# A change to a kernel

A Trainium2 kernel in Tile for eight cores. Each change is traced through the code before it is run; then its result is given, and at the end why.

## The inputs

From the reference program:

~~~python
kernel_name = 'mk_adj_preln_d4_adj_r2_ac5eaf'
~~~

The reference program's inputs, by name, type and shape, before any split over the cores:

~~~text
x: bfloat16 [128, 128, 128]
adj: bfloat16 [128, 128]
L0_gnn_Wg0: bfloat16 [128, 128]
L0_gnn_bg0: bfloat16 [128]
L0_gnn_Wg1: bfloat16 [128, 128]
L0_gnn_bg1: bfloat16 [128]
L0_gnn_Wih: bfloat16 [4, 512, 128]
L0_gnn_Whh: bfloat16 [4, 512, 128]
L0_gnn_bih: bfloat16 [4, 512]
L0_gnn_bhh: bfloat16 [4, 512]
L1_gnn_W1: bfloat16 [128, 128]
L1_gnn_b1: bfloat16 [128]
L1_gnn_W2: bfloat16 [128, 128]
L1_gnn_b2: bfloat16 [128]
L2_gnn_W1: bfloat16 [256, 128]
L2_gnn_b1: bfloat16 [256]
L2_gnn_g1: bfloat16 [256]
L2_gnn_be1: bfloat16 [256]
L2_gnn_W2: bfloat16 [128, 256]
L2_gnn_b2: bfloat16 [128]
L2_gnn_g2: bfloat16 [128]
L2_gnn_be2: bfloat16 [128]
L3_gnn_W1: bfloat16 [128, 256]
L3_gnn_W2: bfloat16 [256, 512]
L3_gnn_W3: bfloat16 [512, 128]
~~~

## The kernel

This version passes the check below. Parts that the changes do not touch are left out, as marked.

~~~python
import numpy as np
from concourse import mybir
F32=mybir.dt.float32; BF16=mybir.dt.bfloat16; I32=mybir.dt.int32
A=mybir.AluOpType; AF=mybir.ActivationFunctionType; AX=mybir.AxisListType
N=128
SC=4.0
F=64
J=16
LAG=2
SHAPES={"cols":([N,64],F32),"lam":([N,F],F32),"SG":([N,64],F32),"e":([N,N+1],F32),"IE":([N,2,N],F32),"BM":([N,2,N],F32),
    "PH":([N,16,2,18],F32),"ST":([N,2,8,2],F32),"Ncf":([N,F],F32),"Nc":([N,F+1],BF16),"iotab":([N,N],BF16),
    "Xn":([N,64],F32),"RS":([N,64],F32),"half":([N,8],F32),
    "lf_W0":([1,2,16],F32),"lf_W1":([1,2,16],F32),"lf_TH":([1,2,16],F32),"lf_FL":([1,1],F32)}
class Eig:
    def __init__(s, tc, pool, psum, adj):
        nc=s.nc=tc.nc; s.tc=tc; s.pool=pool; s.psum=psum
        s.held={}
        def T(n,sh=[N,N],d=F32):
            if n in s.held: return s.held[n]
            t=s.pool.tile(sh,d,name=n)
            return t
        s.T=T
        s.I=T("I"); s.shift=T("shift"); s.iota=T("iota"); s.pts=T("pts",[N,F])
        s.adjb=T("adjb",[N,N],BF16)
        nc.sync.dma_start(s.adjb[:],adj[:,:])
        pl=nc.gpsimd; v=nc.vector
        s.fz=T("fz",[N,512],BF16); v.memset(s.fz[:],0.0)
        rel=T("rel"); fl=dict(allow_small_or_imprecise_dtypes=True)
        pl.iota(rel[:],[[1,N]],base=0,channel_multiplier=-1,**fl)
        v.tensor_scalar(s.I[:],rel[:],0.0,None,A.is_equal)
        s.Ib=T("Ib",[N,N],BF16); v.tensor_scalar(s.Ib[:],rel[:],0.0,None,A.is_equal)
        pl.iota(s.pts[:],[[1,F]],base=0,channel_multiplier=F,**fl)
        pl.iota(s.iota[:],[[1,N]],base=0,channel_multiplier=0,**fl)
        s.pix=T("pix",[N,2]); pl.iota(s.pix[:],[[0,2]],base=0,channel_multiplier=1,**fl)
        v.tensor_scalar(s.shift[:],rel[:],1.0,None,A.is_equal)
    def filler(s,n):
        ft=s.P('fil')
        for a in n: s.mm(ft[:,0:a],s.Ib[:],s.fz[:,0:a])
    def hold(s,names):
        for n in names:
            sh,d=SHAPES.get(n,([N,N],F32)); s.held[n]=s.pool.tile(sh,d,name=n)
    def P(s,tag,n=N):
        return s.psum.tile([N,512],F32,name=tag,tag=tag)
    def mm(s,out,l,r,start=True,stop=True): s.nc.tensor.matmul(out,l,r,start=start,stop=stop)
    def bc(s,ap): return ap.broadcast_to([N,N])
    def setup(s):
        nc=s.nc; v=nc.vector; T=s.T
        s.a=T("a"); v.tensor_copy(s.a[:],s.adjb[:])
        s.filler([512]*9)
        pt=s.P("psA"); nc.tensor.transpose(pt[:,0:N],s.a[:],s.I[:])
        s.filler([512]*5)
        s.at=T("at"); v.tensor_copy(s.at[:],pt[:,0:N])
        c=s.c=T("cols",[N,64]); v.memset(c[:],0.0)
        v.reduce_sum(c[:,0:1],s.a[:],axis=AX.X); v.reduce_sum(c[:,1:2],s.at[:],axis=AX.X)
        jk=s.jk=T("jk")
        v.scalar_tensor_tensor(jk[:],s.a[:],1.0,s.I[:],A.mult,A.mult,accum_out=c[:,2:3])
        deg=c[:,3:4]
        v.tensor_tensor(deg,c[:,0:1],c[:,1:2],A.add); v.tensor_tensor(deg,deg,c[:,2:3],A.subtract)
        v.tensor_scalar(c[:,4:5],deg,1e-30,None,A.max)
        nc.scalar.activation(c[:,5:6],c[:,4:5],AF.Sqrt)
        v.reciprocal(c[:,6:7],c[:,5:6])
        v.tensor_tensor(c[:,9:10],c[:,6:7],c[:,6:7],A.mult); v.tensor_scalar(c[:,9:10],c[:,9:10],c[:,4:5],-0.5,A.mult,A.mult)
        v.scalar_tensor_tensor(c[:,6:7],c[:,9:10],1.5,c[:,6:7],A.add,A.mult)
        v.tensor_scalar(c[:,7:8],deg,0.0,None,A.is_gt)
        di=c[:,8:9]; v.tensor_tensor(di,c[:,6:7],c[:,7:8],A.mult)
        ps=s.P("psB"); s.mm(ps[:,0:N],s.bc(di),s.I[:])
        t=T("As");
        v.tensor_tensor(t[:],s.a[:],s.at[:],A.add)
        v.tensor_scalar(jk[:],s.I[:],deg,2.0,A.mult,A.mult)
        v.tensor_tensor(t[:],jk[:],t[:],A.subtract)
        v.tensor_scalar(t[:],t[:],di,0.5*SC,A.mult,A.mult)
        v.tensor_tensor(t[:],t[:],ps[:,0:N],A.mult)
        v.scalar_tensor_tensor(t[:],s.I[:],-SC,t[:],A.mult,A.add)
        s.As=t
        v.tensor_reduce(c[:,10:11],t[:],AX.X,A.add,apply_absolute_value=True)
        v.scalar_tensor_tensor(jk[:],t[:],1.0,s.I[:],A.mult,A.mult,accum_out=c[:,11:12])
        v.tensor_reduce(c[:,12:13],c[:,11:12],AX.X,A.add,apply_absolute_value=True)
        v.tensor_tensor(c[:,12:13],c[:,10:11],c[:,12:13],A.subtract)
        v.tensor_tensor(c[:,13:14],c[:,11:12],c[:,12:13],A.add)
        v.tensor_tensor(c[:,14:15],c[:,11:12],c[:,12:13],A.subtract)
        ps=s.P("psC"); s.mm(ps[:,0:N],s.bc(c[:,13:14]),s.I[:]); s.mm(ps[:,N:2*N],s.bc(c[:,14:15]),s.I[:])
        v.tensor_reduce(c[:,15:16],ps[:,0:N],AX.X,A.max)
        v.tensor_reduce(c[:,16:17],ps[:,N:2*N],AX.X,A.min)
        v.tensor_tensor(c[:,17:18],c[:,15:16],c[:,16:17],A.subtract)
        v.tensor_scalar(c[:,18:19],c[:,17:18],1.002/(N*F),None,A.mult)
        s.h=c[:,18:19]
        v.tensor_scalar(c[:,19:20],c[:,17:18],-0.001,None,A.mult)
        v.tensor_tensor(c[:,20:21],c[:,16:17],c[:,19:20],A.add); s.lo=c[:,20:21]
        s.lam=T("lam",[N,F]); v.tensor_scalar(s.lam[:],s.pts[:],s.h,s.lo,A.mult,A.add)
    def lanczos(s, steps=N, sturm=True, burst=8, fill=((512,),(512,),(512,),(512,),(512,),(512,))):
        nc=s.nc; v=nc.vector; T=s.T; tc=s.tc; ac=nc.scalar; pl=nc.gpsimd
        X=s.X=T("X"); R=s.R=T("R"); N2=s.N2=T("N2"); ng=s.ng=T("gam"); e2=s.e2=T("e2"); s.ne2=T("ne2")
        BT=[T("BT"),T("BT2")]; jk=T("lsm",[N,64])
        An=T("An"); pl.tensor_scalar(An[:],s.As[:],-1.0,0.0,A.mult,A.add)
        v.tensor_copy(X[:,0:1],s.I[:,0:1]); v.tensor_copy(BT[0][:],s.As[:]); pl.tensor_copy(BT[1][:],s.As[:])
        Ib=s.Ib; fz=s.fz
        v.memset(e2[:,0:1],0.0)
        ft=s.P('fil')
        def filler(n):
            for a in n: s.mm(ft[:,0:a],Ib[:],fz[:,0:a])
        if sturm:
            p=[T("pst%d"%i,[N,F]) for i in range(3)]
            sgn=[T("sgn%d"%i,[N,9*F],BF16) for i in range(2)]
            pl.memset(sgn[0][:,0:F],1.0)
            pl.memset(p[2][:],0.0); pl.memset(p[0][:],1.0)
            psc=T("psc",[N,F]); psc2=T("psc2",[N,F])
            v1=[T("v1%d"%i,[N,F]) for i in range(2)]; us=[T("u%d"%i,[N,F]) for i in range(2)]; prod=T("prod",[N,8*F],BF16)
            cnt=s.P("x5"); s.cntps=cnt
        def st_u(k):
            pk=p[k%3]
            if k%32==0 and k>0:
                pm=p[(k+2)%3]
                v.tensor_tensor(pm[:],pm[:],psc2[:],A.mult)
                v.tensor_tensor(pk[:],pk[:],psc2[:],A.mult)
            v.scalar_tensor_tensor(us[k%2][:],s.lam[:],ng[:,k:k+1],pk[:],A.add,A.mult)
            if k>0: ac.activation(v1[k%2][:],p[(k+2)%3][:],AF.Copy,scale=e2[:,k:k+1])
        def st_p(k):
            pk=p[k%3]; pn=p[(k+1)%3]; u=us[k%2]
            if k>0: v.tensor_tensor(pn[:],u[:],v1[k%2][:],A.subtract)
            else: v.tensor_copy(pn[:],u[:])
            ch=k//8; sl=k%8; sg=sgn[ch%2]; so=sgn[(ch+1)%2]
            ac.activation(sg[:,(sl+1)*F:(sl+2)*F],pn[:],AF.Sign)
            if sl==7:
                if k<N-1: ac.activation(so[:,0:F],pn[:],AF.Sign)
            m=k%32
            if m==28: v.scalar_tensor_tensor(psc[:],pn[:],-1.0,pn[:],A.mult,A.max)
            elif m==29: v.scalar_tensor_tensor(psc[:],pn[:],-1.0,psc[:],A.mult,A.max)
            elif m==30:
                v.tensor_tensor(psc[:],psc[:],pk[:],A.max)
                v.tensor_scalar(psc2[:].bitcast(I32),psc[:].bitcast(I32),0x7F800000,0x7F800000,A.bitwise_and,A.bitwise_xor)
        def st_c(k):
            ch=k//8; sg=sgn[ch%2]
            (v if ch==15 else pl).tensor_tensor(prod[:],sg[:,0:8*F],sg[:,F:9*F],A.mult)
        def st_m(k):
            ch=k//8
            for j in range(8): s.mm(cnt[:,0:F],Ib[:],prod[:,j*F:(j+1)*F],start=(ch==0 and j==0),stop=(ch==15 and j==7))
        pend=None
        with tc.manual_schedule(engines={mybir.EngineType.PE,mybir.EngineType.DVE}):
          for k in range(0,steps,2):
            x=X[:,k:k+1]; x1=X[:,k+1:k+2]; xp=X[:,k-1:k]; r=R[:,k:k+1]; r1=R[:,k+1:k+2]; rp=R[:,k-1:k]
            o=16*((k//2)%4); w=jk[:,o:o+1]; un=jk[:,o+1:o+2]; t=jk[:,o+2:o+3]; yr=jk[:,o+3:o+4]; yr1=jk[:,o+4:o+5]; tc0=jk[:,o+5:o+6]
            last=k==steps-2; resc=k%8==0 and k>0
            pw=s.P("psC"); s.mm(pw[:,0:1],BT[0][:],x)
            if k==0: filler([512]*burst)
            pn=s.P("n0"); s.mm(pn[:,0:1],s.bc(x),x)
            filler(fill[0])
            pa=s.P("psA"); s.mm(pa[:,0:1],An[:],x)
            if pend is not None:
                v.scalar_tensor_tensor(BT[1][:],pend[0],pend[1],BT[0][:],A.mult,A.add)
            v.reciprocal(r,pn[:,0:1])
            if k>0:
                c0=e2[:,k:k+1]
                if resc:
                    v.tensor_tensor(tc0,pn[:,0:1],rp,A.mult); v.tensor_tensor(tc0,tc0,N2[:,k-2:k-1],A.mult); c0=tc0
                    pl.tensor_tensor(e2[:,k:k+1],tc0,N2[:,k-2:k-1],A.mult)
                else: v.tensor_tensor(c0,pn[:,0:1],rp,A.mult)
                v.scalar_tensor_tensor(w,xp,c0,pw[:,0:1],A.mult,A.subtract)
            else: v.tensor_scalar(w,pw[:,0:1],-1.0,None,A.mult)
            if k%8==6: ac.copy(N2[:,k:k+1],pn[:,0:1])
            ac.activation(yr,pa[:,0:1],AF.Copy,scale=r)
            pd=s.P("psD"); s.mm(pd[:,0:1],s.bc(x),w)
            if not last: filler(fill[1])
            pv=s.P("n1"); s.mm(pv[:,0:1],BT[1][:],w)
            pb=s.P("psB"); nc.tensor.transpose(pb[:,0:N],x.broadcast_to([N,N]),s.I[:])
            filler(fill[2])
            if sturm and k>=2: st_u(k-2); st_p(k-2)
            v.tensor_tensor(ng[:,k:k+1],pd[:,0:1],r,A.mult)
            v.scalar_tensor_tensor(x1,x,ng[:,k:k+1],w,A.mult,A.subtract)
            v.scalar_tensor_tensor(un,w,ng[:,k:k+1],pv[:,0:1],A.mult,A.add)
            pn1=s.P("n0"); s.mm(pn1[:,0:1],s.bc(x1),x1)
            pd1=s.P("psD"); s.mm(pd1[:,0:1],s.bc(x1),un)
            filler(fill[3])
            if not last:
                v.scalar_tensor_tensor(BT[0][:],pb[:,0:N],yr,BT[1][:],A.mult,A.add)
                pa=s.P("psA"); s.mm(pa[:,0:1],An[:],x1)
                pb=s.P("psB"); nc.tensor.transpose(pb[:,0:N],x1.broadcast_to([N,N]),s.I[:])
            if sturm and k>=10 and k%8==2: st_m(k-3)
            else: filler(fill[4])
            v.tensor_tensor(e2[:,k+1:k+2],pn1[:,0:1],r,A.mult)
            v.reciprocal(r1,pn1[:,0:1])
            v.tensor_tensor(ng[:,k+1:k+2],pd1[:,0:1],r1,A.mult)
            if not last:
                v.scalar_tensor_tensor(t,x,e2[:,k+1:k+2],un,A.mult,A.add)
                x2=X[:,k+2:k+3]
                if k%8==6:
                    v.scalar_tensor_tensor(t,x1,ng[:,k+1:k+2],t,A.mult,A.subtract)
                    v.tensor_tensor(x2,t,r,A.mult)
                else: v.scalar_tensor_tensor(x2,x1,ng[:,k+1:k+2],t,A.mult,A.subtract)
                ac.activation(yr1,pa[:,0:1],AF.Copy,scale=r1)
                pend=(pb[:,0:N],yr1)
            if sturm and k>=2:
                st_u(k-1); st_p(k-1)
                if (k-1)%8==7: st_c(k-1)
          if sturm:
            for j in (2,1): st_u(steps-j); st_p(steps-j)
            st_c(steps-1); st_m(steps-1)
            s.neg(steps); s.vprep()
          else: s.neg(steps)
    def neg(s,steps): s.nc.vector.tensor_scalar(s.ne2[:,0:steps],s.e2[:,0:steps],-1.0,None,A.mult)
    def tracker(s,lo,hi):
        nc=s.nc; v=nc.vector; T=s.T
        G=T("G"); Xn=T("Xn",[N,64]); RS=T("RS",[N,64]); trk=T("trk",[N,16*8]); half=T("half",[N,8])
        if lo==0:
            v.tensor_copy(G[:],s.I[:]); nc.gpsimd.memset(s.SG[:],0.0); nc.gpsimd.memset(half[:],0.5); v.memset(s.SG[:,0:1],1.0)
        for b in range(lo,hi,8):
            nc.gpsimd.tensor_tensor(RS[:,b:b+8],s.R[:,b:b+8],half[:],A.pow)
            nc.gpsimd.tensor_tensor(Xn[:,b:b+8],s.X[:,b:b+8],RS[:,b:b+8],A.mult)
            for kk in range(max(b,1),b+8):
                s.track(kk,Xn,G,trk)
    def track(s,k,Xn,G,trk):
        nc=s.nc; v=nc.vector
        q=Xn[:,k:k+1]; m=N-k
        pg=s.P("x5"); s.mm(pg[:,0:m],s.bc(q),G[:,k:])
        t=trk[:,16*(k%8):16*(k%8)+16]; al=pg[:,0:1]
        v.tensor_scalar(t[:,0:1],s.SG[:,k-1:k],-2e-6,None,A.mult)
        v.tensor_scalar(t[:,1:2],al,t[:,0:1],2.0,A.is_ge,A.mult)
        v.tensor_scalar(t[:,2:3],t[:,1:2],-1.0,None,A.add)
        v.tensor_scalar(s.SG[:,k:k+1],t[:,2:3],-1.0,None,A.mult)
        v.tensor_scalar(t[:,3:4],al,t[:,2:3],1.0,A.mult,A.add)
        v.reciprocal(t[:,4:5],t[:,3:4])
        v.scalar_tensor_tensor(t[:,5:6],G[:,k:k+1],t[:,2:3],q,A.mult,A.add)
        v.tensor_scalar(t[:,6:7],t[:,5:6],t[:,4:5],-1.0,A.mult,A.mult)
        v.scalar_tensor_tensor(G[:,k+1:],pg[:,1:m],t[:,6:7],G[:,k+1:],A.mult,A.add)
    def counts(s):
        s.nc.vector.tensor_copy(s.T("Ncf",[N,F])[:],s.cntps[:,0:F])
    def bprep(s):
        nc=s.nc; v=nc.vector; T=s.T
        s.Nc=T("Nc",[N,F+1],BF16); v.tensor_copy(s.Nc[:,F:F+1],s.pix[:,0:1])
        s.iotab=T("iotab",[N,N],BF16); nc.gpsimd.tensor_copy(s.iotab[:],s.iota[:])
    def bins(s):
        nc=s.nc; v=nc.vector; T=s.T; c=s.c
        nf=T("Ncf",[N,F])
        v.tensor_scalar(s.Nc[:,0:F],nf[:],0.5,64.0,A.mult,A.add)
        last=c[:,22:23]; v.tensor_scalar(last,nf[:,F-1:F],0.5,64.0,A.mult,A.add)
        ps=s.P("psA"); s.mm(ps[:,0:1],s.shift[:],last)
        G2=T("bG2",[N,N],BF16); v.tensor_scalar(G2[:],s.iotab[:],last,None,A.is_lt)
        H=T("bH",[N,N],BF16)
        v.scalar_tensor_tensor(H[:],s.iotab[:],ps[:,0:1],G2[:],A.is_ge,A.mult)
        ps=s.P("psB"); s.mm(ps[:,0:F+1],H[:],s.Nc[:])
        tmp=T("tmpF",[N,F])
        v.tensor_scalar(tmp[:],ps[:,0:F],s.pix[:,0:1],0.0,A.is_le,A.add,accum_out=c[:,31:32])
# ... lines 242 to 244 left out
    def vprep(s):
        nc=s.nc; v=nc.vector; T=s.T
        e=s.e=T("e",[N,N+1]); v.memset(e[:,0:1],1.0); v.memset(e[:,N:N+1],1.0)
        nc.scalar.activation(e[:,1:N],s.ne2[:,1:N],AF.Sqrt,scale=-1.0)
        ie=T("ie",[N,N+1]); v.reciprocal(ie[:],e[:])
        s.IE=T("IE",[N,2,N]); s.BM=T("BM",[N,2,N])
        nc.gpsimd.tensor_copy(s.IE[:,0,:],ie[:,1:N+1]); nc.gpsimd.tensor_copy(s.IE[:,1,::-1],ie[:,0:N])
        v.tensor_tensor(s.BM[:,0,:],e[:,0:N],ie[:,1:N+1],A.mult); v.memset(s.BM[:,0,0:1],0.0)
        v.tensor_tensor(s.BM[:,1,::-1],e[:,1:N+1],ie[:,0:N],A.mult); v.memset(s.BM[:,1,0:1],0.0)
        S=s.S=8; L=s.L=16
        s.PH=T("PH",[N,2*S,2,L+2]); nc.gpsimd.memset(s.PH[:,:,:,0:2],0.0)
        nc.gpsimd.memset(s.PH[:,:,0,1:2],1.0); nc.gpsimd.memset(s.PH[:,:,1,0:1],1.0)
        s.ST=T("ST",[N,2,S,2]); nc.gpsimd.memset(s.ST[:],0.0); nc.gpsimd.memset(s.ST[:,:,0,0:1],1.0)
    def vecs(s):
        nc=s.nc; v=nc.vector; T=s.T; c=s.c; S=s.S; L=s.L; PH=s.PH; ST=s.ST; e=s.e
        D=T("D"); v.tensor_scalar(D[:],s.ng[:],s.l0,None,A.add)
        C=T("C",[N,2,N])
        v.tensor_tensor(C[:,0,:],D[:],s.IE[:,0,:],A.mult); v.tensor_tensor(C[:,1,:],D[:,::-1],s.IE[:,1,:],A.mult)
        Cv=C[:].rearrange("p d (s l) -> p (d s) l",l=L); Bv=s.BM[:].rearrange("p d (s l) -> p (d s) l",l=L)
        bc2=lambda ap: ap.unsqueeze(2).broadcast_to([N,2*S,2])
        t1=T("vt1",[N,2*S,2]); t2=[T("vt2%d"%i,[N,2*S,2]) for i in range(2)]
        for i in range(L):
# ... lines 267 to 269 left out
        M=T("vM",[N,2*S,2,2]); mx=T("vmx",[N,2*S]);
        v.tensor_reduce(mx[:],PH[:,:,:,L:L+2],AX.XY,A.max,apply_absolute_value=True)
        v.reciprocal(mx[:],mx[:])
        v.tensor_tensor(M[:],PH[:,:,:,L+1:L-1:-1],mx[:].unsqueeze(2).unsqueeze(3).broadcast_to([N,2*S,2,2]),A.mult)
        Mv=M[:].rearrange("p (d s) b c -> p d s b c",d=2)
        u1=T("vu1",[N,2,2]); u2=T("vu2",[N,2,2])
        for k in range(S-1):
            v.tensor_tensor(u1[:],Mv[:,:,k,0,:],ST[:,:,k,0:1].broadcast_to([N,2,2]),A.mult)
            v.tensor_tensor(u2[:],Mv[:,:,k,1,:],ST[:,:,k,1:2].broadcast_to([N,2,2]),A.mult)
            v.tensor_tensor(ST[:,:,k+1,:],u1[:],u2[:],A.add)
        STv=ST[:].rearrange("p d s c -> p (d s) c")
        w1=T("vw1",[N,2*S,L+1]); w2=T("vw2",[N,2*S,L+1])
        v.tensor_tensor(w1[:],PH[:,:,0,1:],STv[:,:,0:1].broadcast_to([N,2*S,L+1]),A.mult)
        nc.gpsimd.tensor_tensor(w2[:],PH[:,:,1,1:],STv[:,:,1:2].broadcast_to([N,2*S,L+1]),A.mult)
        v.tensor_tensor(w1[:],w1[:],w2[:],A.add)
        R=T("vR",[N,2,N]); Rv=R[:].rearrange("p d (s l) -> p (d s) l",l=L)
        v.reciprocal(Rv,w1[:,:,1:])
        v.tensor_tensor(Rv,w1[:,:,0:L],Rv,A.mult)
        v.memset(R[:,:,N-1:N],0.0)
# ... lines 289 to 301 left out
        v.scalar_tensor_tensor(g[:],g[:],1.0,oh[:],A.mult,A.mult,accum_out=c[:,32:33])
        nc.scalar.activation(c[:,26:27],c[:,25:26],AF.Sqrt); v.reciprocal(c[:,27:28],c[:,26:27])
        v.tensor_scalar(z[:],z[:],c[:,27:28],None,A.mult)
        s.lamz=c[:,35:36]
        v.tensor_tensor(c[:,34:35],c[:,27:28],c[:,27:28],A.mult); v.tensor_tensor(c[:,34:35],c[:,34:35],c[:,32:33],A.mult)
        v.tensor_tensor(s.lamz,s.l0,c[:,34:35],A.subtract)
        ps=s.P("psD"); s.mm(ps[:,0:N],s.bc(s.l0),s.I[:])
        s.lmx=T("lmx",[N,1]); v.tensor_reduce(s.lmx[:],ps[:,0:N],AX.X,A.max)
        xt=s.P("psA"); nc.tensor.transpose(xt[:,0:N],s.X[:],s.I[:])
        QT=s.QT=T("QT"); v.tensor_copy(QT[:],xt[:,0:N])
        v.scalar_tensor_tensor(g[:],QT[:],1.0,QT[:],A.mult,A.mult,accum_out=c[:,28:29])
        nc.scalar.activation(c[:,29:30],c[:,28:29],AF.Sqrt); v.reciprocal(c[:,30:31],c[:,29:30])
        v.tensor_scalar(QT[:],QT[:],c[:,30:31],None,A.mult)
        pz=s.P("psB"); nc.tensor.transpose(pz[:,0:N],z[:],s.I[:])
        ZT=T("ZT"); v.tensor_copy(ZT[:],pz[:,0:N])
        pu=s.P("psC"); pt=s.P("psD"); s.mm(pu[:,0:N],QT[:],ZT[:]); s.mm(pt[:,0:N],ZT[:],QT[:])
        s.U=T("U"); s.UT=T("UT"); nc.scalar.copy(s.U[:],pu[:,0:N]); nc.scalar.copy(s.UT[:],pt[:,0:N])
        s.gaps(s.lamz,0)
    def gaps(s,lam,it):
        nc=s.nc; v=nc.vector
        LR=s.LR=s.T("LR%d"%it); W=s.W=s.T("Wg%d"%it)
        pc=s.P("fil"); s.mm(pc[:,0:N],s.bc(lam),s.I[:])
        nc.scalar.copy(LR[:],pc[:,0:N])
        v.scalar_tensor_tensor(W[:],LR[:],lam,s.I[:],A.subtract,A.add)
        v.reciprocal(W[:],W[:])
        nc.gpsimd.tensor_tensor(W[:],W[:],s.I[:],A.subtract)
    def refine(s,it):
        nc=s.nc; v=nc.vector; c=s.c; ac=nc.scalar
        if it==0: s.rt=[s.T("rt%d"%i) for i in range(5)]
        AX_,GL,D,E,jk=s.rt; W=s.W; LR=s.LR
        pa=s.P("psA"); s.mm(pa[:,0:N],s.As[:],s.U[:]); pg=s.P("psB"); s.mm(pg[:,0:N],s.U[:],s.U[:])
        ac.copy(AX_[:],pa[:,0:N])
        v.tensor_tensor(GL[:],pg[:,0:N],LR[:],A.mult)
        pb=s.P("psC"); s.mm(pb[:,0:N],s.U[:],AX_[:])
        v.scalar_tensor_tensor(jk[:],pg[:,0:N],1.0,s.I[:],A.mult,A.mult,accum_out=c[:,33:34])
        v.tensor_scalar(c[:,36:37],c[:,33:34],-0.5,1.5,A.mult,A.add)
        ac.activation(D[:],s.I[:],AF.Copy,scale=c[:,36:37])
        v.tensor_tensor(E[:],pb[:,0:N],GL[:],A.subtract)
        v.tensor_tensor(E[:],E[:],W[:],A.mult)
        v.tensor_scalar(E[:],E[:],0.5,-0.5,A.min,A.max)
        v.tensor_tensor(E[:],E[:],D[:],A.add)
        pu=s.P("psA"); pt=s.P("psD"); s.mm(pu[:,0:N],s.UT[:],E[:]); s.mm(pt[:,0:N],E[:],s.UT[:])
        if it==0:
            v.scalar_tensor_tensor(jk[:],pb[:,0:N],1.0,s.I[:],A.mult,A.mult,accum_out=c[:,32:33])
            v.reciprocal(c[:,34:35],c[:,33:34]); v.tensor_tensor(c[:,38:39],c[:,32:33],c[:,34:35],A.mult)
        ac.copy(s.U[:],pu[:,0:N]); ac.copy(s.UT[:],pt[:,0:N])
        if it==0: s.gaps(c[:,38:39],1)
    def raw(s,pack):
# ... lines 350 to 353 left out
        nc.gpsimd.tensor_copy(sel[:,3:4],s.I[:,0:1])
        ps=s.P("psD"); s.mm(ps[:,0:4],qt[:],sel[:])
        qc=T("qc",[N,4]); v.tensor_copy(qc[:],ps[:,0:4])
        w=T("sw",[N,16])
        v.tensor_scalar(w[:,1:2],s.lmx[:],SC,None,A.add)
        v.tensor_tensor(w[:,2:3],w[:,1:2],w[:,1:2],A.mult)
        ps=s.P("psB"); s.mm(ps[:,0:4],s.U[:],qc[:])
        sv=T("sv",[N,4]); v.tensor_copy(sv[:],ps[:,0:4])
        sq=T("sq",[N,4]); v.tensor_tensor(sq[:],sv[:],sv[:],A.mult)
# ... lines 363 to 378 left out
class Leaf:
    n=16; ITERS=30
    fresh=True
    def __init__(s,e): s.e=e; s.nc=e.nc; s.T=e.T
    def again(s): s.fresh=True
    def prep(s):
        e=s.e; nc=s.nc; v=nc.vector; T=s.T; n=s.n
        d=s.d=T("lf_d",[N,n]); b=s.b=T("lf_b",[N,n]); c=s.c=T("lf_c",[N,16])
        s.ne=e.ne2
        nc.scalar.activation(b[:],e.ne2[:,1:n+1],AF.Sqrt,scale=-1.0)
        v.tensor_scalar(d[:],e.ng[:,0:n],-1.0,SC,A.mult,A.add)
        v.tensor_tensor(d[:,n-1:n],d[:,n-1:n],b[:,n-1:n],A.subtract)
        lam=T("lf_lam",[N,F]); v.tensor_scalar(lam[:],e.lam[:],SC,None,A.add)
# ... lines 392 to 394 left out
        for k in range(n):
            pk=p[k%3]; pm=p[(k+2)%3]; pn=p[(k+1)%3]
            v.scalar_tensor_tensor(u[:],lam[:],d[:,k:k+1],pk[:],A.subtract,A.mult)
            v.scalar_tensor_tensor(pn[:],pm[:],s.ne[:,k:k+1],u[:],A.mult,A.add)
            nc.scalar.activation(sg[:,(k+1)*F:(k+2)*F],pn[:],AF.Sign)
        pr=T("lf_pr",[N,n*F],BF16)
        v.tensor_tensor(pr[:],sg[:,0:n*F],sg[:,F:(n+1)*F],A.mult)
# ... lines 402 to 405 left out
        on=T("lf_on",[N,1]); v.memset(on[:],1.0)
        ps=e.P("psA"); s.e.mm(ps[0:n,0:1],le[:],on[:])
        th=s.th=T("lf_th",[n,1])
        v.tensor_scalar(th[:],ps[0:n,0:1],-0.5,e.h[0:n,:],A.add,A.mult)
# ... lines 410 to 413 left out
        s.W=[T("lf_W%d"%i,[1,2,n]) for i in range(2)]; s.TH=T("lf_TH",[1,2,n])
        ps=e.P("psB")
        e.mm(ps[0:1,0:n],z[:,n-1:n],I); e.mm(ps[0:1,n:2*n],z[:,0:1],I); e.mm(ps[0:1,2*n:3*n],th[:],I); e.mm(ps[0:1,3*n:4*n],th[:],I)
        v.tensor_copy(s.W[0][:].rearrange("p a b -> p (a b)"),ps[0:1,0:2*n]); v.tensor_copy(s.TH[:].rearrange("p a b -> p (a b)"),ps[0:1,2*n:4*n])
        s.FL=T("lf_FL",[1,1]); v.memset(s.FL[:],1.0)
    def twist(s,it):
# ... lines 420 to 427 left out
        for k in range(n-1):
            kb=n-1-k
            v.reciprocal(rf[:,k:k+1],qf[:,k:k+1]); v.reciprocal(rb[:,kb:kb+1],qb[:,kb:kb+1])
            v.tensor_scalar(qf[:,k+1:k+2],rf[:,k:k+1],ne[:,k+1:k+2],D[:,k+1:k+2],A.mult,A.add)
            v.tensor_scalar(qb[:,kb-1:kb],rb[:,kb:kb+1],ne[:,kb:kb+1],D[:,kb-1:kb],A.mult,A.add)
# ... lines 433 to 437 left out
        v.scalar_tensor_tensor(g,g,1.0,g2,A.mult,A.mult,accum_out=c[:,1:2])
# ... lines 439 to 443 left out
        v.scalar_tensor_tensor(g,z,1.0,z,A.mult,A.mult,accum_out=c[:,2:3])
        v.reciprocal(c[:,3:4],c[:,2:3])
        v.tensor_scalar(s.th[:],c[:,1:2],c[:,3:4],s.th[:],A.mult,A.add)
        if it==1:
            nc.scalar.activation(c[:,4:5],c[:,3:4],AF.Sqrt)
            v.tensor_scalar(z,z,c[:,4:5],None,A.mult)
    def iterate(s,it):
# ... lines 451 to 454 left out
        SQ=s.SQ; S=s.S; V=s.V; W=s.W[it%2]; Wo=s.W[(it+1)%2]; TH=s.TH; th=TH[:,0,:]
        o=32*(it%2); sc=lambda i,j=1: S[:,o+i:o+i+j]
        w=W[:,0,:]; vv=V[:,0,:]; a=sc(6); d1=sc(7)
        v.tensor_tensor(SQ[:,0:2,:],W[:],W[:],A.mult)
        v.tensor_reduce(sc(25),w,AX.X,A.max,apply_absolute_value=True)
        v.tensor_tensor(SQ[:,2:4,:],SQ[:,0:2,:],TH[:],A.mult)
        v.tensor_reduce(sc(20),SQ[:,0,:],AX.X,A.max)
        v.tensor_reduce(sc(0,4),SQ[:],AX.X,A.add)
        v.reciprocal(sc(4,2),sc(0,2))
        v.reciprocal(sc(26),sc(25))
        v.tensor_tensor(sc(6,2),sc(2,2),sc(4,2),A.mult)
        v.scalar_tensor_tensor(vv,th,a,w,A.subtract,A.mult)
# ... lines 467 to 470 left out
        v.scalar_tensor_tensor(V[:,2,:],V[:,1,:],1.0,th,A.mult,A.mult,accum_out=sc(9))
        v.reciprocal(sc(10),sc(8))
        v.scalar_tensor_tensor(V[:,8,:],V[:,1,:],sc(4),V[:,6,:],A.mult,A.mult,accum_out=sc(14))
        v.tensor_tensor(sc(11),sc(8),sc(4),A.mult)
# ... lines 475 to 487 left out
        v.tensor_scalar(V[:,8,:],vv,sc(14),1e8,A.mult,A.mult)
        v.reciprocal(sc(23),sc(21))
        v.scalar_tensor_tensor(V[:,8,:],w,sc(22),V[:,8,:],A.mult,A.add)
        v.tensor_scalar(V[:,6,:],V[:,6,:],sc(22),1.0,A.max,A.min)
        v.scalar_tensor_tensor(V[:,3,:],sc(19).broadcast_to([1,n]),sc(23),V[:,2,:],A.mult,A.add)
        v.tensor_scalar(sc(28),sc(14),1e-8,None,A.add)
        v.scalar_tensor_tensor(V[:,3,:],V[:,3,:],0.0,V[:,3,:],A.is_equal,A.add)
        v.scalar_tensor_tensor(V[:,8,:],V[:,8,:],sc(26),V[:,6,:],A.mult,A.mult)
        v.reciprocal(V[:,7,:],V[:,3,:])
        v.scalar_tensor_tensor(V[:,9,:],W[:,1,:],sc(28),V[:,6,:],A.mult,A.mult)
        v.tensor_tensor(Wo[:,0,:],V[:,7,:],V[:,8,:],A.mult)
# ... lines 499 to 503 left out
    def finish(s,pack):
        e=s.e; nc=s.nc
        on=s.T("lf_o1",[1,N]); nc.vector.memset(on[:],1.0)
        ps=e.P("psC"); e.mm(ps[:,0:1],on[:],s.FL[:])
        nc.vector.tensor_copy(pack[:,N+7:N+8],ps[:,0:1])
import concourse.bass as bass
from concourse.replica_groups import get_cc_xor_peer_info
from concourse.kernels.custom_comms.mesh import tile_mesh_alltoall_device
RG=[list(range(8))]
B=16
s_end=object(); ST1=1; ST3=2
class Net:
    def __init__(s, tc, pool, psum, ins, e):
        s.nc=tc.nc; s.tc=tc; s.pool=pool; s.psum=psum; s.ins=ins; s.e=e; s.i=0; s.evi=0
        s.tags=["n0","n1"]; s.evm=None; s.keep={}; s.pat="va"
    def T(s,n,sh,d=BF16):
        if n in s.keep: return s.keep[n]
        return s.pool.tile(sh,d,name=n)
    def hold(s,n,sh,d=BF16): s.keep[n]=s.pool.tile(sh,d,name=n)
    def np(s,d=F32):
        t=s.tags[s.i%len(s.tags)]; s.i+=1
        return s.psum.tile([N,512] if d==F32 else [N,1024],d,name=t,tag=t)
    def mm(s,out,l,r,start=True,stop=True): s.nc.tensor.matmul(out,l,r,start=start,stop=stop)
    def ev(s,out,in_,relu=False,bias=None,eng=None):
        nc=s.nc
        eng=eng or s.evm
        if eng is None:
            eng=s.pat[s.evi%len(s.pat)]; s.evi+=1
        if eng=="a":
            nc.scalar.activation(out,in_,AF.Relu if relu else AF.Identity,bias=bias if bias is not None else 0.0)
        elif relu:
            if bias is None: nc.vector.tensor_scalar(out,in_,0.0,None,A.max)
            else: nc.vector.tensor_scalar(out,in_,bias,0.0,A.add,A.max)
        elif bias is not None: nc.vector.tensor_scalar(out,in_,bias,None,A.add)
        else: nc.vector.tensor_copy(out,in_)
    def w(s,n,sh,src):
        t=s.T("w_"+n,sh); s.nc.sync.dma_start(t[:],src); return t
    def load0(s):
# ... lines 542 to 549 left out
        s.bg0=T("bg0",[2,N]); s.bg1=T("bg1",[1,4,N])
        dq(s.bg0[:],ins["L0_gnn_bg0"][None,:].broadcast_to([2,N]))
        dq(s.bg1[:],ins["L0_gnn_bg1"][None,None,:].broadcast_to([1,4,N]))
        s.whh=w("whh",[N,16,N],ins["L0_gnn_Whh"].rearrange("p (g u) h -> u (p g) h",u=N))
        s.b2=T("b2",[16,2,N])
        dq(s.b2[:,0,:],ins["L0_gnn_bih"].rearrange("p (g u) -> (p g) u",u=N))
        dq(s.b2[:,1,:],ins["L0_gnn_bhh"].rearrange("p (g u) -> (p g) u",u=N))
    def load1(s):
# ... lines 558 to 563 left out
        dq(s.vec[5:7,:],ins["L2_gnn_be1"].rearrange("(a u) -> a u",u=N))
        s.b2r=T("b2r",[1,4,N]); dq(s.b2r[:],ins["L1_gnn_b2"][None,None,:].broadcast_to([1,4,N]))
        s.L2W1=w("l2w1",[N,2,N],ins["L2_gnn_W1"].rearrange("(a u) d -> u a d",u=N))
        s.L2W2=w("l2w2",[N,2*N],ins["L2_gnn_W2"][:,:])
# ... lines 568 to 570 left out
    def prep0(s):
# ... lines 572 to 582 left out
        for src,dst,p0 in ((s.wih,s.wihT,0),(s.whh,s.whhT,1)):
            for p in range(p0,4):
                pt=s.np(BF16)
                for g in range(4): nc.tensor.transpose(pt[:,g*N:(g+1)*N],src[:,4*p+g,:],Ib[:])
                s.ev(dst[:,4*p:4*p+4,:].rearrange("a b c -> a (b c)"),pt[:,0:512])
        bs=T("bs",[16,N],F32); v.tensor_tensor(bs[:],s.b2[:,0,:],s.b2[:,1,:],A.add)
        ps=s.np(); nc.tensor.transpose(ps[:,0:16],bs[:],e.I[0:16,0:16])
        s.bl=T("bl",[N,16],F32); v.tensor_copy(s.bl[:],ps[:,0:16])
    def prep1(s):
        nc=s.nc; v=nc.vector; T=s.T; e=s.e; Ib=e.Ib
        nc.gpsimd.memset(s.keep["ones1"][:],1.0); s.ones1=s.keep["ones1"]
        vf=T("vf",[8,N],F32); v.tensor_copy(vf[0:7,:],s.vec[0:7,:])
        ps=s.np(); nc.tensor.transpose(ps[:,0:7],vf[0:7,:],e.I[0:7,0:7])
        s.vc=T("vc",[N,8],F32); s.ev(s.vc[:,0:7],ps[:,0:7])
        s.w1T=T("w1T",[N,2,N]); s.w2T=T("w2T",[N,2,N])
        pt=s.np(BF16)
        for a in range(2):
            nc.tensor.transpose(pt[:,a*N:(a+1)*N],s.L2W1[:,a,:],Ib[:])
            nc.tensor.transpose(pt[:,(2+a)*N:(3+a)*N],s.L2W2[:,a*N:(a+1)*N],Ib[:])
        s.ev(s.w1T[:].rearrange("a b c -> a (b c)"),pt[:,0:256]); s.ev(s.w2T[:].rearrange("a b c -> a (b c)"),pt[:,256:512])
        c=e.c
        d=T("dg2",[N,4],F32)
        v.tensor_scalar(d[:,0:1],c[:,3:4],1.0,None,A.add)
        nc.scalar.activation(d[:,1:2],d[:,0:1],AF.Sqrt); v.reciprocal(d[:,2:3],d[:,1:2])
        ps=s.np(); s.mm(ps[:,0:N],d[:,2:3].broadcast_to([N,N]),e.I[:])
        ah=T("ahf",[N,N],F32); nc.gpsimd.tensor_tensor(ah[:],e.at[:],e.I[:],A.add)
        nc.gpsimd.tensor_scalar(ah[:],ah[:],d[:,2:3],0.0,A.mult,A.add)
        s.ahT=T("ahT",[N,N]); v.tensor_tensor(s.ahT[:],ah[:],ps[:,0:N],A.mult)
        s.wtT=T("wtT",[N,N]); nc.gpsimd.tensor_tensor(s.wtT[:],e.at[:],e.at[:],A.mult)
    def l0(s):
# ... lines 613 to 615 left out
        for g in range(NL//4):
            g1=T("g1_%d"%(g%2),[N,512]); s.agg(g1[:],h0,g,s.adjT[:])
            ps=s.np(); s.mm(ps[:],s.Wg0[:],g1[:],True,False)
            s.mm(ps[:],s.bg0[:],s.rs2[:].rearrange(f),False,True)
            h1=T("h1_%d"%(g%2),[N,512]); s.ev(h1[:],ps[:],relu=True)
            ps=s.np()
            s.mm(ps[:],s.on1[:],s.bg1[:].rearrange(f),True,False)
            for j in range(4): s.mm(ps[:,j*N:(j+1)*N],h1[:,j*N:(j+1)*N],s.Wg1[:],False,j==3)
            y2=T("y2_%d"%(g%2),[N,512]); s.ev(y2[:],ps[:])
            ps=s.np()
            for j in range(4): s.mm(ps[:,j*N:(j+1)*N],y2[:,j*N:(j+1)*N],s.adjT[:])
            s.ev(h2[:,4*g:4*g+4,:].rearrange(f),ps[:],relu=True)
        k=0
        for p in range(1,5):
            nw=N//p; sizes={1:[4]*7,2:[7]*4,3:[10,9,9],4:[14,14]}[p]
            G=[]; b0=0
            for nb in sizes: G.append(dict(b=b0,nb=nb,h=None,c=None)); b0+=nb
            for t in range(p):
                for S in G:
# ... lines 635 to 637 left out
                    for gi,nm in ((0,"i"),(2,"g"),(1,"f"),(3,"o")):
                        if nm=="f" and t==0: continue
                        ps=s.np(); pv=ps[:,0:n].rearrange("p (a b) -> p a b",b=nw)
                        s.mm(pv,s.wihT[:,4*(p-1)+gi,:],x,True,t==0)
                        if t: s.mm(pv,s.whhT[:,4*(p-1)+gi,:],S["h"][:,0:n].rearrange("p (a b) -> p a b",b=nw),False,True)
                        o=T("lg_%s%d"%(nm,k%2),[N,512])
                        nc.scalar.activation(o[:,0:n],ps[:,0:n],AF.Tanh if nm=="g" else AF.Sigmoid,bias=s.bl[:,4*(p-1)+gi:4*(p-1)+gi+1])
                        gates[nm]=o
                    c=T("lc_%d"%(k%5),[N,512],F32)
# ... lines 647 to 653 left out
                    if t==p-1:
                        v.tensor_tensor(x,ov.rearrange("p (a b) -> p a b",b=nw),th[:,0:n].rearrange("p (a b) -> p a b",b=nw),A.mult)
                    else:
                        hp=T("lh_%d"%(k%5),[N,512])
                        v.tensor_tensor(hp[:,0:n],ov,th[:,0:n],A.mult)
                        S["h"]=hp
                    S["c"]=c; k+=1
        s.addT(s.x1,s.xb,h2,B)
        for g in range(3):
            pt=s.np(BF16)
            for j in range(4): nc.tensor.transpose(pt[:,j*N:(j+1)*N],h2[:,B+4*g+j,:],s.e.Ib[:])
            v.tensor_tensor(s.snd[:,5+g,:],pt[:,0:512],s.xb[:,B+4*g:B+4*g+4,:].rearrange(f),A.add)
    def take4(s):
        nc=s.nc; v=nc.vector; T=s.T; pl=nc.gpsimd; ac=nc.scalar
        r3=s.rcv[:,0:4,:].rearrange("p a (b c) -> p (a b) c",c=N)
        sm=T("l1sm",[N,B],F32); sq=T("l1sq",[N,B],F32); jk=T("l1jk",[N,N])
        for b in range(B):
            ac.activation(s.x1[:,b,:],r3[:,b,:],AF.Copy,accum_out=sm[:,b:b+1])
            ac.activation(jk[:],r3[:,b,:],AF.Square,accum_out=sq[:,b:b+1])
        mv=T("l1mv",[N,3,B],F32)
        pl.tensor_scalar(mv[:,0,:],sm[:],1.0/N,0.0,A.mult,A.add)
        pl.tensor_tensor(mv[:,1,:],mv[:,0,:],mv[:,0,:],A.mult)
        pl.tensor_scalar(mv[:,2,:],sq[:],1.0/N,0.0,A.mult,A.add)
        pl.tensor_tensor(mv[:,1,:],mv[:,2,:],mv[:,1,:],A.subtract)
        pl.tensor_scalar(mv[:,1,:],mv[:,1,:],0.0,1e-5,A.max,A.add)
        ac.activation(mv[:,2,:],mv[:,1,:],AF.Sqrt)
        r=T("l1r",[N,2,B],F32); v.reciprocal(r[:,0,:],mv[:,2,:])
        pl.tensor_tensor(r[:,1,:],mv[:,0,:],r[:,0,:],A.mult); pl.tensor_scalar(r[:,1,:],r[:,1,:],-1.0,0.0,A.mult,A.add)
        for b in range(B):
            ac.activation(s.h[:,b,:],r3[:,b,:],AF.Relu,bias=r[:,1,b:b+1],scale=r[:,0,b:b+1])
    def ln(s,src,nm,B=B,h=None):
        nc=s.nc; v=nc.vector; T=s.T
# ... lines 686 to 690 left out
        nc.scalar.activation(r[:],mv[:,:,1],AF.Sqrt,bias=eps[:])
        v.reciprocal(r[:],r[:])
        v.scalar_tensor_tensor(nb[:],mv[:,:,0],-1.0,r[:],A.mult,A.mult)
        h=h or s.h
        for b in range(B):
            if b%2==0 or s.evm: nc.scalar.activation(h[:,b,:],src[:,b,:],AF.Relu,bias=nb[:,b:b+1],scale=r[:,b:b+1])
            else:
                v.tensor_scalar(h[:,b,:],src[:,b,:],r[:,b:b+1],nb[:,b:b+1],A.mult,A.add)
                v.tensor_scalar(h[:,b,:],h[:,b,:],0.0,None,A.max)
        return h
    def warm(s,k,src):
        ft=s.psum.tile([N,512],F32,name="fil",tag="fil")
        for i in range(k): s.mm(ft[:],s.e.Ib[:],src)
    def lng(s,src,nm,g):
# ... lines 705 to 709 left out
        nc.scalar.activation(r[:,q],mv[:,q,1],AF.Sqrt,bias=s.eps[:])
        v.reciprocal(r[:,q],r[:,q])
        v.scalar_tensor_tensor(nb[:,q],mv[:,q,0],-1.0,r[:,q],A.mult,A.mult)
        for b in range(4*g,4*g+4):
            if b%2==0: nc.scalar.activation(s.h[:,b,:],src[:,b,:],AF.Relu,bias=nb[:,b:b+1],scale=r[:,b:b+1])
            else:
                v.tensor_scalar(s.h[:,b,:],src[:,b,:],r[:,b:b+1],nb[:,b:b+1],A.mult,A.add)
                v.tensor_scalar(s.h[:,b,:],s.h[:,b,:],0.0,None,A.max)
    def agg(s,out,h,g,rhs):
        ps=s.np()
        for j in range(4): s.mm(ps[:,j*N:(j+1)*N],h[:,4*g+j,:],rhs)
        s.ev(out,ps[:])
    def addT(s,dst,src,hT,B=B):
        nc=s.nc
        for g in range(B//4):
            pt=s.np(BF16)
            for j in range(4): nc.tensor.transpose(pt[:,j*N:(j+1)*N],hT[:,4*g+j,:],s.e.Ib[:])
            f="p a b -> p (a b)"
            nc.vector.tensor_tensor(dst[:,4*g:4*g+4,:].rearrange(f),pt[:,0:512],src[:,4*g:4*g+4,:].rearrange(f),A.add)
    def l1b(s,g):
        nc=s.nc; v=nc.vector; T=s.T; e=s.e; h=s.h
        Ub=s.Ub; UTb=s.UTb
        s.x2=s.x1; f="p a b -> p (a b)"
        ag=T("ag1_%d"%g,[N,512]); s.agg(ag[:],h,g,Ub[:])
        yield
        ps=s.np(); s.mm(ps[:],s.L1W1[:],ag[:])
        hm=T("hm1_%d"%g,[N,512]); s.ev(hm[:],ps[:],relu=True,bias=s.vc[:,0:1])
        yield
        s.warm(1,hm[:])
        ps=s.np(); s.mm(ps[:],s.ones1[:],s.b2r[:].rearrange(f),True,False)
        for j in range(4): s.mm(ps[:,j*N:(j+1)*N],hm[:,j*N:(j+1)*N],s.L1W2[:],False,j==3)
        o=T("o1_%d"%g,[N,512]); s.ev(o[:],ps[:])
        yield
        ps=s.np(); s.mm(ps[:],UTb[:],o[:])
        v.tensor_tensor(s.x2[:,4*g:4*g+4,:].rearrange(f),ps[:],s.x1[:,4*g:4*g+4,:].rearrange(f),A.add)
        yield
    @staticmethod
    def drive(gens,stagger):
        t=0; gens=list(gens); live=set(range(len(gens)))
        while live:
            for g in sorted(live):
                if t>=g*stagger and next(gens[g],s_end) is s_end: live.discard(g)
            t+=1
    def bnx(s,st,k,nm):
# ... lines 754 to 767 left out
        eps=T("eps_"+nm,[N,1],F32); nc.gpsimd.memset(eps[:],1e-5)
        nc.scalar.activation(va[:],va[:],AF.Sqrt,bias=eps[:],scale=0.125)
        v.reciprocal(va[:],va[:])
        return m,va
    def l2(s):
# ... lines 773 to 775 left out
        def part(g):
            yield from s.l1b(g)
            s.lng(s.x2,"l2",g)
            yield
            ag=T("ag2_%d"%g,[N,512]); s.agg(ag[:],h,g,s.ahT[:])
            yield
            s.warm(1,ag[:])
            for a in range(2):
                ps=s.np(); s.mm(ps[:],s.w1T[:,a,:],ag[:])
                v.bn_stats(st[:,a,g,:],ps[:])
                nc.scalar.copy(xw[:,a,g*512:(g+1)*512],ps[:])
            yield
        s.pat="a"
# ... lines 789 to 811 left out
        def add(g):
            ps=s.np()
            for j in range(4):
                s.mm(ps[:,j*N:(j+1)*N],o[:,4*g+j,:],dg[:],j==0,False)
            s.mm(ps[:],s.ones1[:],row[:].unsqueeze(1).broadcast_to([1,4,N]),False,True)
            v.tensor_tensor(s.x3[:,4*g:4*g+4,:].rearrange(f),ps[:],s.x2[:,4*g:4*g+4,:].rearrange(f),A.add)
        s.add=add
    def l3(s,out):
        nc=s.nc; v=nc.vector; T=s.T; e=s.e; tc=s.tc; f="p a b -> p (a b)"; h=s.h
        every=[nc.dram_tensor("every%d"%g,[8,4,N,N],BF16) for g in range(4)]; mine=[T("mine%d"%g,[N,4,N]) for g in range(4)]
        with tc.collective(replica_groups=RG,shared_outs=[t[:] for t in every],sems=4) as cc:
            EP=mybir.EngineType
# ... lines 824 to 891 left out
LEAF=5; TRK=6; MAIN=7; NL=28
def input_shard_spec():
    return {}
def kernel(tc, ins, outs):
    nc=tc.nc
    pid=nc.partition_id()
    with tc.sbuf_pool(name="sb",bufs=1) as pool, tc.psum_pool(name="ps",bufs=1) as psum:
# ... lines 899 to 901 left out
        pack=pool.tile([N,N+8],BF16,name="pack"); nc.gpsimd.memset(pack[:],0.0)
        n.snd=pool.tile([N,8,512],BF16,name="snd"); n.rcv=pool.tile([N,8,512],BF16,name="rcv"); nc.gpsimd.memset(n.snd[:],0.0)
        n.on1=pool.tile([1,N],BF16,name="on1"); nc.gpsimd.memset(n.on1[:],1.0)
        n.hold("x1",[N,B,N],F32); n.hold("h_ln",[N,B,N]); n.hold("ones1",[1,N]); n.hold("vc",[N,8],F32)
        n.hold("w1T",[N,2,N]); n.hold("w2T",[N,2,N]); n.hold("ahT",[N,N]); n.hold("wtT",[N,N])
        n.x1=n.keep["x1"]; n.h=n.keep["h_ln"]
# ... lines 908 to 910 left out
        CUT=27; TC=40
        def arm(p): e.pool=n.pool=p
# ... lines 913 to 950 left out
~~~

## The check

Each version is built for the chip and then run in the instruction-level simulator with its race detector on. The run must end, and the outputs must be finite and agree with the reference within bounds. A version can fail by a data race, a semaphore race, a deadlock, NaN or inf, wrong values, a read of memory that it has not written, or a refusal by the build. The simulator fills memory that was never written with NaN and refuses most reads of bytes that still belong to an earlier tile. Tile gives a tile its slot at its first write; tiles of one tag take their slots in the order in which the code first writes them, while other ready work may be reordered; a deadlock over slots is found when the kernel is built.

## Change 1, to the kernel above

~~~diff
--- before.py
+++ after.py
@@ -87,12 +87,11 @@
         v.tensor_scalar(c[:,19:20],c[:,17:18],-0.001,None,A.mult)
         v.tensor_tensor(c[:,20:21],c[:,16:17],c[:,19:20],A.add); s.lo=c[:,20:21]
         s.lam=T("lam",[N,F]); v.tensor_scalar(s.lam[:],s.pts[:],s.h,s.lo,A.mult,A.add)
-    def lanczos(s, steps=N, sturm=True, burst=8, fill=((512,),(512,),(512,),(512,),(512,),(512,))):
+    def lanczos(s, steps=N, sturm=True, burst=14, fill=((),(512,256),(512,512,512))):
         nc=s.nc; v=nc.vector; T=s.T; tc=s.tc; ac=nc.scalar; pl=nc.gpsimd
         X=s.X=T("X"); R=s.R=T("R"); N2=s.N2=T("N2"); ng=s.ng=T("gam"); e2=s.e2=T("e2"); s.ne2=T("ne2")
-        BT=[T("BT"),T("BT2")]; jk=T("lsm",[N,64])
-        An=T("An"); pl.tensor_scalar(An[:],s.As[:],-1.0,0.0,A.mult,A.add)
-        v.tensor_copy(X[:,0:1],s.I[:,0:1]); v.tensor_copy(BT[0][:],s.As[:]); pl.tensor_copy(BT[1][:],s.As[:])
+        BT=T("BT"); jk=T("lsm",[N,64])
+        v.tensor_copy(X[:,0:1],s.I[:,0:1]); v.tensor_copy(BT[:],s.As[:])
         Ib=s.Ib; fz=s.fz
         v.memset(e2[:,0:1],0.0)
         ft=s.P('fil')
@@ -134,65 +133,59 @@
         def st_m(k):
             ch=k//8
             for j in range(8): s.mm(cnt[:,0:F],Ib[:],prod[:,j*F:(j+1)*F],start=(ch==0 and j==0),stop=(ch==15 and j==7))
-        pend=None
         with tc.manual_schedule(engines={mybir.EngineType.PE,mybir.EngineType.DVE}):
           for k in range(0,steps,2):
             x=X[:,k:k+1]; x1=X[:,k+1:k+2]; xp=X[:,k-1:k]; r=R[:,k:k+1]; r1=R[:,k+1:k+2]; rp=R[:,k-1:k]
-            o=16*((k//2)%4); w=jk[:,o:o+1]; un=jk[:,o+1:o+2]; t=jk[:,o+2:o+3]; yr=jk[:,o+3:o+4]; yr1=jk[:,o+4:o+5]; tc0=jk[:,o+5:o+6]
+            o=16*((k//2)%4); wu=jk[:,o:o+2]; w=jk[:,o:o+1]; t=jk[:,o+2:o+3]; y=jk[:,o+3:o+4]; y1=jk[:,o+4:o+5]; tc0=jk[:,o+5:o+6]; z=jk[:,o+6:o+7]; rx=jk[:,o+7:o+8]; xu=jk[:,o+8:o+10]; un=jk[:,o+9:o+10]
             last=k==steps-2; resc=k%8==0 and k>0
-            pw=s.P("psC"); s.mm(pw[:,0:1],BT[0][:],x)
+            if k>0:
+                rpx=rp
+                if resc: rpx=rx; pl.tensor_tensor(rx,rp,N2[:,k-2:k-1],A.mult)
+                ac.activation(z,xp,AF.Copy,scale=rpx)
+            pw=s.P("psC"); s.mm(pw[:,0:1],BT[:],x)
             if k==0: filler([512]*burst)
             pn=s.P("n0"); s.mm(pn[:,0:1],s.bc(x),x)
             filler(fill[0])
-            pa=s.P("psA"); s.mm(pa[:,0:1],An[:],x)
-            if pend is not None:
-                v.scalar_tensor_tensor(BT[1][:],pend[0],pend[1],BT[0][:],A.mult,A.add)
+            if sturm and k>=4: st_u(k-3); st_p(k-3)
+            v.tensor_scalar(w,pw[:,0:1],-1.0,None,A.mult)
+            pd=s.P("psD"); s.mm(pd[:,0:1],s.bc(x),w)
+            pv=s.P("n1"); s.mm(pv[:,0:1],BT[:],w)
+            pb=s.P("psB"); nc.tensor.transpose(pb[:,0:N],x.broadcast_to([N,N]),s.I[:])
+            filler(fill[1])
             v.reciprocal(r,pn[:,0:1])
             if k>0:
-                c0=e2[:,k:k+1]
                 if resc:
-                    v.tensor_tensor(tc0,pn[:,0:1],rp,A.mult); v.tensor_tensor(tc0,tc0,N2[:,k-2:k-1],A.mult); c0=tc0
-                    pl.tensor_tensor(e2[:,k:k+1],tc0,N2[:,k-2:k-1],A.mult)
-                else: v.tensor_tensor(c0,pn[:,0:1],rp,A.mult)
-                v.scalar_tensor_tensor(w,xp,c0,pw[:,0:1],A.mult,A.subtract)
-            else: v.tensor_scalar(w,pw[:,0:1],-1.0,None,A.mult)
+                    v.tensor_tensor(tc0,pn[:,0:1],rpx,A.mult); pl.tensor_tensor(e2[:,k:k+1],tc0,N2[:,k-2:k-1],A.mult)
+                else: v.tensor_tensor(e2[:,k:k+1],pn[:,0:1],rp,A.mult)
             if k%8==6: ac.copy(N2[:,k:k+1],pn[:,0:1])
-            ac.activation(yr,pa[:,0:1],AF.Copy,scale=r)
-            pd=s.P("psD"); s.mm(pd[:,0:1],s.bc(x),w)
-            if not last: filler(fill[1])
-            pv=s.P("n1"); s.mm(pv[:,0:1],BT[1][:],w)
-            pb=s.P("psB"); nc.tensor.transpose(pb[:,0:N],x.broadcast_to([N,N]),s.I[:])
-            filler(fill[2])
-            if sturm and k>=2: st_u(k-2); st_p(k-2)
+            if k>0: v.scalar_tensor_tensor(y,w,r,z,A.mult,A.subtract)
+            else: v.tensor_tensor(y,w,r,A.mult)
             v.tensor_tensor(ng[:,k:k+1],pd[:,0:1],r,A.mult)
             v.scalar_tensor_tensor(x1,x,ng[:,k:k+1],w,A.mult,A.subtract)
             v.scalar_tensor_tensor(un,w,ng[:,k:k+1],pv[:,0:1],A.mult,A.add)
-            pn1=s.P("n0"); s.mm(pn1[:,0:1],s.bc(x1),x1)
-            pd1=s.P("psD"); s.mm(pd1[:,0:1],s.bc(x1),un)
-            filler(fill[3])
-            if not last:
-                v.scalar_tensor_tensor(BT[0][:],pb[:,0:N],yr,BT[1][:],A.mult,A.add)
-                pa=s.P("psA"); s.mm(pa[:,0:1],An[:],x1)
-                pb=s.P("psB"); nc.tensor.transpose(pb[:,0:N],x1.broadcast_to([N,N]),s.I[:])
-            if sturm and k>=10 and k%8==2: st_m(k-3)
-            else: filler(fill[4])
+            ac.copy(xu[:,0:1],x1)
+            pn1=s.P("psA"); s.mm(pn1[:,0:2],s.bc(x1),xu)
+            if not last: pb1=s.P("n0"); nc.tensor.transpose(pb1[:,0:N],x1.broadcast_to([N,N]),s.I[:])
+            if sturm and k>=10 and k%8==2: st_m(k-3); filler(fill[2][1:])
+            else: filler(fill[2])
+            if not last: v.scalar_tensor_tensor(BT[:],pb[:,0:N],y,BT[:],A.mult,A.add)
+            if sturm and k>=2: st_u(k-2); st_p(k-2)
+            if sturm and k>=2 and (k-2)%8==6: pass
+            if sturm and k>=4 and (k-3)%8==7: st_c(k-3)
+            v.reciprocal(r1,pn1[:,0:1])
             v.tensor_tensor(e2[:,k+1:k+2],pn1[:,0:1],r,A.mult)
-            v.reciprocal(r1,pn1[:,0:1])
-            v.tensor_tensor(ng[:,k+1:k+2],pd1[:,0:1],r1,A.mult)
+            if not last: v.tensor_tensor(y1,un,r1,A.mult)
+            v.tensor_tensor(ng[:,k+1:k+2],pn1[:,1:2],r1,A.mult)
             if not last:
                 v.scalar_tensor_tensor(t,x,e2[:,k+1:k+2],un,A.mult,A.add)
                 x2=X[:,k+2:k+3]
+                v.scalar_tensor_tensor(BT[:],pb1[:,0:N],y1,BT[:],A.mult,A.add)
                 if k%8==6:
                     v.scalar_tensor_tensor(t,x1,ng[:,k+1:k+2],t,A.mult,A.subtract)
                     v.tensor_tensor(x2,t,r,A.mult)
                 else: v.scalar_tensor_tensor(x2,x1,ng[:,k+1:k+2],t,A.mult,A.subtract)
-                ac.activation(yr1,pa[:,0:1],AF.Copy,scale=r1)
-                pend=(pb[:,0:N],yr1)
-            if sturm and k>=2:
-                st_u(k-1); st_p(k-1)
-                if (k-1)%8==7: st_c(k-1)
           if sturm:
-            for j in (2,1): st_u(steps-j); st_p(steps-j)
+            for j in (3,2,1): st_u(steps-j); st_p(steps-j)
             st_c(steps-1); st_m(steps-1)
             s.neg(steps); s.vprep()
           else: s.neg(steps)
~~~

### Trace

1. Hunks in order.
 - Signature: `burst` 8→14, and `fill` goes from six tuples to three, `((),(512,256),(512,512,512))`.
 - Set-up: `BT2` and `An` are dropped, leaving one `BT` [128,128] F32.
 - Loop head: new columns of `jk` (`lsm`, 64 wide): w=o, t=o+2, y=o+3, y1=o+4, tc0=o+5, z=o+6, rx=o+7, xu=o+8..9, un=o+9.
 - First half: z on ScalarE, rx on GpSimd, `st_u(k-3); st_p(k-3)` early, w without the xp term, and pd, pv, pb earlier.
 - Second half: y from w; one two-column matmul pn1 in psA; pb1 in n0; `st_m(k-3)`; both BT updates in place; `st_u(k-2); st_p(k-2)`; then `st_c(k-3)`.
 - Tail: `for j in (3,2,1)`.

2. Columns. o = 16*((k//2)%4) is 0, 16, 32 or 48. The highest column used is 48+9=57, below 64. `un` is xu's second column, and `ac.copy(xu[:,0:1],x1)` writes the first. Both are written before `s.mm(pn1[:,0:2],s.bc(x1),xu)`. At k=0 z is not read, because y takes the `tensor_tensor(y,w,r)` branch. The columns close.

3. Fill indices. The body uses only fill[0], fill[1], fill[2] and `fill[2][1:]`. The default has three entries and an empty tuple emits nothing. Whether the call overrides it is in left-out lines of `kernel`.

4. PSUM tags, one slot each. In trip k, n0 holds pn, read by `reciprocal(r,...)`, the e2 (or tc0) line and, for k%8==6, `ac.copy(N2...)`. All of these precede `pb1=s.P("n0")` in code order. pb1 is read by the second BT update, before the next trip's pn. psA holds pn1, read by the r1, e2 and ng lines of the same trip. psB's pb is read by the first BT update before the next pb. psD and n1 have one tile per trip. Does any PE write wait on a DVE read that itself waits on a later PE instruction? The reads of pn come before x1, and pb1 comes after pn1, which needs x1. No cycle arises.

5. Algebra of BT. mm(out, BT, x) gives BT^T x. With BT containing the updates for all earlier columns, w = -(Ax) + xp·|x|²/|xp|². Then w·r - xp·rp = -Ax·r, which is what `y` holds and what the old `yr` held. For k=8, x was scaled by 1/N2[6], so the xp coefficient gains N2[6], and `rpx=rx` multiplies rp by N2[:,k-2]. e2 = pn·rp·N2·N2, as before. pv uses BT before x's update, as the old BT[1] did. un is -Ax1 up to rounding, so `y1=un*r1` matches the old `yr1`. The recurrence closes, apart from rounding differences that cannot be sized here.

6. In-place BT. The two updates read and write the same elements of BT at equal addresses, and pw and pv of the trip are earlier readers in code order. Tile tracks these dependencies across engines, so the next pw waits for both updates.

7. Sturm step order. k=2 does step 0. k=4 does steps 1 (k-3) and 2 (k-2). k=6 does 3 and 4. k=126 does 123 and 124. The tail does 125, 126 and 127. Every index appears once and in order. Step k-3 needs ng and e2 of earlier trips, already written.

8. Sign buffers. At k=10 `st_p(7)` writes sgn[0] slot 8 and the carry `so[:,0:F]` of sgn[1]; `st_p(8)` then writes sgn[1][:,F:2F]. Chunk 0 in sgn[0] is intact until step 15's carry at k=18, so `st_c(7)` in trip 10 would read whole signs.

9. Chunk product and count: is `prod` written before `st_m` reads it? The reader is `if sturm and k>=10 and k%8==2: st_m(k-3); filler(fill[2][1:])`. The writer is `if sturm and k>=4 and (k-3)%8==7: st_c(k-3)`. (k-3)%8==7 means k%8==2, so both run in the same trip, and the reader stands first in the code. Before the change, `st_c(k-1)` fired at k%8==0: st_c(7) ran at k=8 and st_m(7) at k=10, two steps of k apart in the right order.

10. First trip that reaches it, k=10. `st_m(7)` issues eight matmuls `s.mm(cnt[:,0:F],Ib[:],prod[:,j*F:(j+1)*F],...)`, with start=True at j=0. Earlier firings of `st_c`: k=4, 6 and 8 give k-3 = 1, 3 and 5, none of which is 7 mod 8. So no `st_c` has run. Does anything else write `prod`? It is created by `prod=T("prod",[N,8*F],BF16)` with no memset. The memsets in the set-up of `lanczos` cover `e2[:,0:1]`, `sgn[0][:,0:F]`, `p[2]` and `p[0]`. `prod` is not in SHAPES, and a hold would only create the tile, not fill it. The matmul therefore reads 512 bf16 columns that nothing has written.

11. Could scheduling move `st_c(7)` ahead? Dependencies follow code order. The read comes first, so the GpSimd `tensor_tensor(prod[:],...)` becomes a write after that read. PE is in `manual_schedule` and keeps the written order. GpSimd is not in that list, but its write cannot pass a recorded earlier reader. As Tile gives a slot at the first write, the tile has no written contents at this read at all.

12. Later trips. At k=18 `st_m(15)` reads prod from `st_c(7)` (chunk 0). At k=122 `st_m(119)` reads chunk 13, because `st_c(119)` for chunk 14 comes after it. The tail runs `st_c(127)` and then `st_m(127)`, so chunk 15 overwrites chunk 14 before it is counted. Even with benign initial bytes the counts would lose eight signs per point. The first accumulation with NaN bytes would also leave NaN in cnt, since later chunks add to it.

13. Remaining places. `z` on ScalarE takes a [128,1] pointer scale in SBUF, which is legal. `rx` on GpSimd has SBUF operands only. `v.tensor_scalar(w,pw...)` and `v.scalar_tensor_tensor(un,...pv...)` each take one PSUM tensor. `tensor_tensor(ng[:,k+1],pn1[:,1:2],r1)` has one PSUM input. `pb` of the last trip has no reader, which holds no later slot because its write alone completes it. These are legal.

14. Weighing. The recurrence, PSUM slots and columns close. The swap of `st_m` and `st_c` in one trip is certain on every schedule for a core that runs the Sturm path, and it is met first at k=10 as a read of `prod` with no earlier writer. The lost chunk 14 and NaN counts come later. The forecast is a failure by a read of memory never written.

Verdict before the run: it reads memory that it has not written, or goes out of bounds (chance of passing: 3 in 100).

### Result

The version read memory that it had not written, or went out of bounds.

~~~text
concourse.bass_interp.WorkerFailure: Worker process crashed during simulation: 8 (exit code 1)
Worker 8 raised RuntimeError: Attempt to read data for sbuf tensor prod_5091 (id: 377) accessed memory that's uninitialized
~~~

## Trying a fix

Steps 9 and 10 found this fault: the uninitialized tile prod_5091 on worker 8 is `prod`, read by `st_m(7)` before `st_c(7)`. Counting one trip after the product, with `k%8==4` and `k-5`, supplies the missing order and also saves chunk 14.

~~~diff
--- before.py
+++ after.py
@@ -167,5 +167,5 @@
             pn1=s.P("psA"); s.mm(pn1[:,0:2],s.bc(x1),xu)
             if not last: pb1=s.P("n0"); nc.tensor.transpose(pb1[:,0:N],x1.broadcast_to([N,N]),s.I[:])
-            if sturm and k>=10 and k%8==2: st_m(k-3); filler(fill[2][1:])
+            if sturm and k>=12 and k%8==4: st_m(k-5); filler(fill[2][1:])
             else: filler(fill[2])
             if not last: v.scalar_tensor_tensor(BT[:],pb[:,0:N],y,BT[:],A.mult,A.add)
~~~

Products of chunks 0 to 14 are written at k=10, 18 to 122 and counted at k=12, 20 to 124; the tail handles chunk 15. Each count precedes the next overwrite of `prod`, and `start` still falls on chunk 0. No tile or PSUM slot is added. The remaining risk is the changed recurrence's rounding, or a second fault in the rewritten loop that the early stop hid; its slots and algebra close on recounting. Chance of passing: 86 in 100.

The patched version passed the check.

The run confirms that the order closes the fault and that the changed recurrence stays within the check's bounds; the patched version was not run on a chip. The patch cures the fault: it moves one reader and adds no dependency beyond the one the count needs. It gives up only the count in the same trip as the product. Moving `st_m(k-3)` below `st_c(k-3)` in the same trip would give the same order in the code; that was not run.

## Why change 1 failed

The rule, from the code: a chunk's `st_c`, the only writer of `prod`, must stand before its `st_m`, the only reader. Before the change `st_c(k-1)` at k=8 stood ahead of `st_m(k-3)` at k=10. A chip would be harmed (not run): the first matmuls would sum stale SBUF bytes, and `st_c(127)` would overwrite chunk 14 uncounted. The order in the code settles that.

The trace in hindsight. Steps 9 and 10 decided it, and they hold; step 12 followed the same swap on to the loss of chunk 14. Recounting gives the same trips, 10, 18 and 122, the same 512 columns of `prod`, and column 57 as the highest of `jk`. Step 3 left open the call in lines left out of `kernel`. The patched version keeps the rest of change 1 and passes, which settles for the simulator the rounding doubt of step 5, the slots of step 4 and the operands of step 13.

To carry over. When a software-pipelined loop's stages are shifted by a trip, recompute the trip and the position within it of every producer and consumer of a shared buffer, beginning with the first trip that fires the consumer.
